# A change to a kernel

A Trainium2 kernel in Tile. Each change is traced through the code before it is run; then its result is given, and at the end why.

## The inputs

The reference program's inputs, by name, type and shape:

~~~text
x: float32 [512, 768]
src: int32 [8704]
dst: int32 [8704]
edge_type_3: int32 [8704]
edge_type_4: int32 [8704]
L0_gnn_W1: float32 [768, 6144]
L0_gnn_a_src1: float32 [8, 768]
L0_gnn_a_dst1: float32 [8, 768]
L0_gnn_b1: float32 [6144]
L0_gnn_W2: float32 [6144, 768]
L0_gnn_a_src2: float32 [1, 768]
L0_gnn_a_dst2: float32 [1, 768]
L0_gnn_b2: float32 [768]
L1_gnn_W1: float32 [3, 768, 768]
L1_gnn_q1: float32 [768, 4]
L1_gnn_k1: float32 [768, 4]
L1_gnn_b1: float32 [768]
L1_gnn_W2: float32 [3, 768, 768]
L1_gnn_q2: float32 [768, 1]
L1_gnn_k2: float32 [768, 1]
L1_gnn_b2: float32 [768]
L2_gnn_W1: float32 [4, 768, 768]
L2_gnn_root1: float32 [768, 768]
L2_gnn_b1: float32 [768]
L2_gnn_W2: float32 [4, 768, 768]
L2_gnn_root2: float32 [768, 768]
L2_gnn_b2: float32 [768]
L2_gnn_W3: float32 [4, 768, 768]
L2_gnn_root3: float32 [768, 768]
L2_gnn_b3: float32 [768]
L3_gnn_W1: float32 [768, 768]
L3_gnn_b1: float32 [768]
L3_gnn_W2: float32 [768, 768]
L3_gnn_b2: float32 [768]
~~~

## The kernel

This version passes the check below. Parts that the changes do not touch are left out, as marked.

~~~python
from contextlib import ExitStack
import concourse.bass as bass
import concourse.tile as tile
from concourse import mybir
from concourse.masks import make_identity
# ... lines 6 to 11 stand in the diff
AF = mybir.ActivationFunctionType
ALU = mybir.AluOpType
AX = mybir.AxisListType
PSUM = bass.MemoryType.PSUM
P = 128
NEG = -1.0e30
BIG = 3.0e38
# ... lines 19 to 24 stand in the diff
    N, D = a["x"].shape
    (E,) = a["src"].shape
    NB = N // P
    KC = D // P
    HD = D // 2
    NCH = E // P
    R3, R4 = a["L1_gnn_W1"].shape[0], a["L2_gnn_W1"].shape[0]
    H0, H1 = a["L0_gnn_a_src1"].shape[0], a["L1_gnn_q1"].shape[1]
    assert N == 512 and D == 768 and E % P == 0 and H1 == 4
# ... lines 34 to 42 stand in the diff
    turn = [0]
    def evacuate(dst, src):
        turn[0] += 1
        if turn[0] % 2:
# ... lines 47 to 53 stand in the diff
            t = wpool.tile([P, KC // 2, D], F32, tag="w", name=f"{name}_{j}")
            nc.sync.dma_start(t, rows[:, j * (KC // 2) : (j + 1) * (KC // 2), :])
            blocks += [t[:, c, :] for c in range(KC // 2)]
        return blocks
    def row_on_all(pool, v, name, tag, bufs=None):
# ... lines 59 to 65 stand in the diff
            e = setup.tile([P, NCH], I32, tag=name, name=f"{name}_i")
            nc.scalar.dma_start(e, a[name].rearrange("(p c) -> p c", p=P))
            edges[name] = const.tile([P, NCH], F32, tag=name, name=f"{name}_f")
            nc.vector.tensor_copy(edges[name], e)
        nc.sync.dma_start(x, a["x"].rearrange("(b p) d -> p b d", p=P))
        nkeys = max(R3, R4) * N
        keys_i = setup.tile([P, nkeys], I32, tag="keys", name="keys_i")
# ... lines 73 to 75 left out
        ident = const.tile([P, P], F32, tag="ident", name="ident")
        make_identity(nc, ident)
        eps = const.tile([P, 1], F32, tag="eps", name="eps")
        nc.vector.memset(eps, LN_EPS)
        ones = const.tile([P, 1], F32, tag="ones", name="ones")
# ... lines 81 to 83 left out
        brow = setup.tile([nrows, P], F32, tag="brow", name="brow")
        first, at = {}, 0
# ... lines 86 to 94 left out
    def bias_column(name, c):
        return bcols[:, first[name] + c : first[name] + c + 1]
# ... lines 97 to 103 left out
    def count_edges(pool, key, r):
        banks = [bank(f"cnt_{key}_{r}_{b}") for b in range(NB)]
        for c in range(NCH):
            hot_d = pool.tile([P, N], F16, tag="hot_d", name=f"hot_d_{key}_{r}_{c}")
            nc.vector.tensor_scalar(
                hot_d, keys[:, :N], edges["dst"][:, c : c + 1], None, op0=ALU.is_equal
            )
            hot_s = pool.tile([P, N], F16, tag="hot_s", name=f"hot_s_{key}_{r}_{c}")
            nc.vector.tensor_scalar(
                hot_s, keys[:, r * N : (r + 1) * N], edges[key][:, c : c + 1], None,
                op0=ALU.is_equal,
            )
            for b in range(NB):
                nc.tensor.matmul(
                    banks[b], hot_d[:, b * P : (b + 1) * P], hot_s,
                    start=(c == 0), stop=(c == NCH - 1),
                )
        return banks
    def transpose_nodes(dst, rows, b, name):
        for j in range(2):
            pt = bank(f"{name}_t{b}_{j}")
            for i in range(KC // 2):
                c = j * (KC // 2) + i
                nc.tensor.transpose(
                    pt[:, i * P : (i + 1) * P], rows[:, c * P : (c + 1) * P], ident
                )
            evacuate(
                dst[:, j * (KC // 2) : (j + 1) * (KC // 2), b * P : (b + 1) * P],
                pt[:, :HD].rearrange("p (c n) -> p c n", n=P),
            )
    def project(xT, w, b, name):
        halves = []
        for j in range(2):
            ph = bank(f"{name}_{b}_{j}")
            for k in range(KC):
                nc.tensor.matmul(
                    ph[:, :HD], xT[:, k, b * P : (b + 1) * P], w[k][:, j * HD : (j + 1) * HD],
                    start=(k == 0), stop=(k == KC - 1),
# ... lines 142 to 148 stand in the diff
        up = tmp.tile([P, N], F32, tag="elu_r", name=f"{name}_r")
        nc.scalar.activation(up, ps, AF.Relu, bias=bias)
        nc.vector.scalar_tensor_tensor(dst, ex, -1.0, up, op0=ALU.add, op1=ALU.add)
    def softmax_weights(z, mask, cnt, name):
        nc.vector.scalar_tensor_tensor(z, z, SLOPE, z, op0=ALU.mult, op1=ALU.max)
        nmax = small.tile([P, 1], F32, tag="nmax", name=f"{name}_nmax")
        nc.vector.tensor_tensor_reduce(
            out=z, in0=z, in1=mask, scale=-1.0, scalar=BIG,
            op0=ALU.add, op1=ALU.min, accum_out=nmax,
        )
        nc.scalar.activation(z, z, AF.Exp, bias=nmax, scale=-1.0)
        den = small.tile([P, 1], F32, tag="den", name=f"{name}_den")
        nc.vector.tensor_tensor_reduce(
            out=z, in0=z, in1=cnt, scale=1.0, scalar=SOFT_EPS,
            op0=ALU.mult, op1=ALU.add, accum_out=den,
        )
        nc.vector.reciprocal(den, den)
        nc.vector.tensor_scalar_mul(z, z, den)
    def transpose_weights(dst, z, b, nk, name):
        for g in range(nk // NB):
            pt = bank(f"{name}_{b}_{g}")
            for i in range(NB):
                k = g * NB + i
                nc.tensor.transpose(pt[:, i * P : (i + 1) * P], z[:, k * P : (k + 1) * P], ident)
            evacuate(
# ... lines 174 to 202 stand in the diff
                po = bank(f"{name}_o{b}_{j}")
                sl = slice(j * HD, (j + 1) * HD)
                for k in range(nk):
                    nc.tensor.matmul(
# ... lines 207 to 217 stand in the diff
            dst, packed, DIGIT * k, (1 << DIGIT) - 1,
            op0=ALU.logical_shift_right, op1=ALU.bitwise_and,
        )
    with tc.tile_pool(name="pack", bufs=1) as pack, tc.tile_pool(name="hotp", bufs=4) as hot:
        pairs = {1: (9, 1), 2: (65, 1), 3: (513, 1), 4: (241, 17), 5: (331, 99)}
        t3, t4 = types["edge_type_3"], types["edge_type_4"]
        jj = pack.tile([P, NCH], F32, tag="jj", name="jj")
        low = pack.tile([P, NCH], F32, tag="low", name="low")
        term = pack.tile([P, NCH], F32, tag="term", name="term")
        fac = [pack.tile([P, NCH], F32, tag=f"fac{i}", name=f"fac{i}") for i in range(2)]
        nc.vector.scalar_tensor_tensor(jj, t4, 3.0, t3, op0=ALU.add, op1=ALU.subtract)
        nc.vector.tensor_scalar(term, t4, float(R4 - 1), None, op0=ALU.is_lt)
        nc.vector.tensor_tensor(jj, jj, term, op=ALU.mult)
        nc.vector.tensor_scalar(term, t3, 2.0, 56.0, op0=ALU.is_equal, op1=ALU.mult)
        nc.vector.tensor_scalar(low, t3, 1.0, 7.0, op0=ALU.is_ge, op1=ALU.mult)
# ... lines 233 to 243 left out
        banks = [bank(f"pk_{b}") for b in range(NB)]
        for c in range(NCH):
            cc = slice(c, c + 1)
            hot_d = hot.tile([P, N], F16, tag="hot_d", name=f"hot_d_{c}")
            nc.vector.tensor_scalar(
                hot_d, keys[:, :N], edges["dst"][:, cc], fac[0][:, cc],
                op0=ALU.is_equal, op1=ALU.mult,
            )
            hot_s = hot.tile([P, N], F16, tag="hot_s", name=f"hot_s_{c}")
            nc.vector.tensor_scalar(
                hot_s, keys[:, :N], edges["src"][:, cc], fac[1][:, cc],
                op0=ALU.is_equal, op1=ALU.mult,
            )
            for b in range(NB):
                nc.tensor.matmul(
                    banks[b], hot_d[:, b * P : (b + 1) * P], hot_s,
# ... lines 260 to 268 stand in the diff
        total = pack.tile([P, NB, N], F32, tag="total", name="total")
        nc.vector.tensor_add(total, d[0], d[1])
        nc.vector.tensor_add(total, total, d[2])
        seen = pack.tile([P, 2], F32, tag="seen", name="seen")
        flat = total.rearrange("p b n -> p (b n)")
        nc.vector.tensor_reduce(seen[:, 0:1], flat, axis=AX.X, op=ALU.add)
        nc.vector.tensor_reduce(seen[:, 1:2], flat, axis=AX.X, op=ALU.max)
        nc.vector.tensor_scalar(
            seen[:, 1:2], seen[:, 1:2], float((1 << DIGIT) - 1), MANY, op0=ALU.is_gt, op1=ALU.mult
        )
        nc.vector.tensor_add(seen[:, 0:1], seen[:, 0:1], seen[:, 1:2])
        pf = bank("pf")
# ... lines 281 to 286 stand in the diff
        xT = node.tile([P, KC, N], F32, tag="xT", name="xT_0")
        for b in range(NB):
            transpose_nodes(xT, x[:, b, :], b, "x0")
        if fits:
            with tc.tile_pool(name="dig3", bufs=2) as work:
                packed = work.tile([P, NB, N], I32, tag="packed", name="packed3", bufs=1)
                nc.sync.dma_start(packed, packed_store)
                for r in range(R3):
                    d = work.tile([P, NB, N], I32, tag="d", name=f"d3_{r}")
                    digit(d, packed, r)
                    nc.scalar.copy(c3[:, :, r, :], d)
        else:
            with tc.tile_pool(name="hot3", bufs=4) as hot:
                for r in range(R3):
# ... lines 301 to 307 left out
        with (
            tc.tile_pool(name="l0", bufs=1) as l0,
            tc.tile_pool(name="l0_h", bufs=7) as hpool,
            tc.tile_pool(name="l0_w", bufs=2) as work,
        ):
# ... lines 313 to 316 left out
            h2 = [l0.tile([P, D], F32, tag=f"h2_{b}", name=f"h2_{b}") for b in range(NB)]
# ... lines 318 to 329 left out
            def weights(cols, name):
# ... lines 331 to 336 left out
                for b in range(NB):
                    z = work.tile([P, N], F32, tag="z", name=f"{name}_z{b}", bufs=5)
                    nc.scalar.activation(z, pk, AF.Identity, bias=cols[:, 1, b : b + 1])
                    softmax_weights(z, mask[:, b, :], ctot[:, b, :], f"{name}_{b}")
                    zs.append(z)
                return zs
            def transposed(zs, name):
                wT = work.tile([P, NB, N], F32, tag="wT", name=f"{name}_wT")
                for b in range(NB):
                    transpose_weights(wT, zs[b], b, NB, f"{name}_wt")
                return wT
            class Head:
                def __init__(self, i):
                    self.i, self.name = i, f"g{i}"
# ... lines 351 to 357 stand in the diff
                    h = hpool.tile([P, D], F32, tag="h", name=f"{self.name}_h{b}")
                    for j, ph in enumerate(project(xT, self.w, b, f"{self.name}_p")):
                        evacuate(h[:, j * HD : (j + 1) * HD], ph[:, :HD])
                    self.h.append(h)
                    score_columns(self.cols, self.rows, h, b, self.name)
                def score(self):
                    self.z = weights(self.cols, self.name)
                def aggregate(self):
                    wT = transposed(self.z, self.name)
                    self.y = []
                    for c in range(KC):
                        po = bank(f"{self.name}_o{c}")
                        for k in range(NB):
                            nc.tensor.matmul(
                                po, self.h[k][:, c * P : (c + 1) * P], wT[:, k, :],
# ... lines 373 to 382 stand in the diff
                            ph = bank(f"{self.name}_s{b}_{j}")
                            for k in range(KC):
                                nc.tensor.matmul(
                                    ph[:, :HD], self.y[k][:, b * P : (b + 1) * P], w[k][:, sl],
                                    start=(k == 0), stop=(k == KC - 1),
                                )
                            if self.i == 0:
                                evacuate(h2[b][:, sl], ph[:, :HD])
                            else:
                                nc.vector.tensor_add(h2[b][:, sl], h2[b][:, sl], ph[:, :HD])
# ... lines 393 to 395 left out
            for i in range(H0):
# ... lines 397 to 403 left out
                head.aggregate()
                if after:
                    after.project(3)
                head.second()
                head = after
            rows2 = attention_rows(a["L0_gnn_a_src2"][0], a["L0_gnn_a_dst2"][0], "g_last")
            cols2 = small.tile([P, 2, NB], F32, tag="cols", name="g_last_cols")
            for b in range(NB):
                score_columns(cols2, rows2, h2[b], b, "g_last")
# ... lines 413 to 419 stand in the diff
        with (
            tc.tile_pool(name="l1", bufs=1) as l1,
            tc.tile_pool(name="l1_w", bufs=2) as work,
        ):
            xr = [l1.tile([P, NB, D], F32, tag=f"xr{r}", name=f"xr{r}") for r in range(R3)]
            def typed_nodes(xT, w, q, k, heads, name):
                qk = l1.tile([P, KC, 2 * heads], F32, tag=f"qk{heads}", name=f"{name}_qk")
                nc.gpsimd.dma_start(qk[:, :, :heads], q.rearrange("(c p) h -> p c h", p=P))
                nc.gpsimd.dma_start(qk[:, :, heads:], k.rearrange("(c p) h -> p c h", p=P))
                cols = l1.tile([P, R3, NB, 2 * heads], F32, tag=f"cols{heads}", name=f"{name}_cols")
                def columns(r, b):
                    rT = work.tile([P, KC, P], F32, tag="rT", name=f"{name}_rT{r}_{b}")
                    transpose_nodes(rT, xr[r][:, b, :], 0, f"{name}_{r}_{b}")
                    pc = bank(f"{name}_c{r}_{b}")
                    for c in range(KC):
                        nc.tensor.matmul(
                            pc[:, : 2 * heads], rT[:, c, :], qk[:, c, :],
                            start=(c == 0), stop=(c == KC - 1),
                        )
# ... lines 439 to 445 stand in the diff
                        if late:
                            columns(*late)
                        late = r, b
                columns(*late)
                return cols
            def weights(cols, heads, h, name):
                keys_on_all = work.tile([P, R3, N], F32, tag="kk", name=f"{name}_kk", bufs=1)
                for r in range(R3):
                    pk = bank(f"{name}_k{r}")
                    for b in range(NB):
                        nc.tensor.transpose(
                            pk[:, b * P : (b + 1) * P],
                            cols[:, r, b, heads + h : heads + h + 1].to_broadcast([P, P]), ident,
# ... lines 459 to 461 left out
                for b in range(NB):
                    z = work.tile([P, R3 * N], F32, tag="z", name=f"{name}_z{b}", bufs=3)
                    for r in range(R3):
                        nc.scalar.activation(
                            z[:, r * N : (r + 1) * N], keys_on_all[:, r, :], AF.Identity,
                            bias=cols[:, r, b, h : h + 1],
                        )
                    cnt = c3[:, b].rearrange("p r n -> p (r n)")
# ... lines 470 to 474 left out
            def transposed(zs, name):
                wT = work.tile([P, NK, N], F32, tag="wT", name=f"{name}_wT", bufs=1)
# ... lines 477 to 479 left out
            cols = typed_nodes(xT, a["L1_gnn_W1"], a["L1_gnn_q1"], a["L1_gnn_k1"], H1, "r1")
            xT = node.tile([P, KC, N], F32, tag="xT", name="xT_1b")
            open_banks = {}
            def aggregate(h, wT):
                lo, hi = h * (D // H1), (h + 1) * (D // H1)
                while lo < hi:
                    c, p0 = divmod(lo, P)
                    m = min(P - p0, hi - lo)
                    if c not in open_banks:
                        open_banks[c] = bank(f"r1_o{c}")
                    for k in range(NK):
                        r, b = divmod(k, NB)
                        nc.tensor.matmul(
                            open_banks[c][p0 : p0 + m, :], xr[r][:, b, lo : lo + m], wT[:, k, :],
# ... lines 494 to 500 stand in the diff
                zs = weights(cols, H1, h + 1, f"r1_{h + 1}") if h + 1 < H1 else None
                aggregate(h, wT)
                if zs:
# ... lines 504 to 515 stand in the diff
        all_types(adj)
        for b in range(NB):
            diag = adj[:, b, b * P : (b + 1) * P]
            nc.vector.tensor_add(diag, diag, ident)
        c3_stack.close()
        with ExitStack() as l2_stack:
            l2_m = l2_stack.enter_context(tc.tile_pool(name="l2_m", bufs=1))
            mT = l2_m.tile([P, R4, NB, N], F32, tag="mT", name="mT")
            with tc.tile_pool(name="cnt4", bufs=2) as work, tc.tile_pool(name="hot4", bufs=4) as hot:
                def mean_matrix(r, cnt):
                    deg = small.tile([P, NB], F32, tag="deg", name=f"deg{r}")
                    nc.vector.tensor_reduce(deg, cnt, axis=AX.X, op=ALU.add)
                    nc.vector.tensor_scalar_max(deg, deg, 1.0)
                    nc.vector.reciprocal(deg, deg)
                    for b in range(NB):
                        nc.vector.tensor_scalar_mul(cnt[:, b, :], cnt[:, b, :], deg[:, b : b + 1])
# ... lines 532 to 557 stand in the diff
                mean_matrix(*late)
            l2 = l2_stack.enter_context(tc.tile_pool(name="l2", bufs=1))
# ... lines 560 to 566 stand in the diff
                            evacuate(hr[:, b, j * HD : (j + 1) * HD], ph[:, :HD])
                    h.append(hr)
                return h
            NK4 = R4 * NB
            cur = xT
# ... lines 572 to 578 stand in the diff
                    cs = slice(c * P, (c + 1) * P)
                    for k in range(KC):
                        nc.tensor.matmul(po, root[k][:, cs], cur[:, k, :], start=(k == 0), stop=False)
                    for k in range(NK4):
                        r, b = divmod(k, NB)
                        nc.tensor.matmul(
                            po, h[r][:, b, cs], mT[:, r, b, :], start=False, stop=(k == NK4 - 1)
                        )
                    nc.scalar.activation(
                        new[:, c, :], po, AF.Relu, bias=bias_column(f"L2_gnn_b{i}", c)
# ... lines 589 to 602 stand in the diff
            nc.scalar.activation(dinv, dinv, AF.Sqrt)
            nc.vector.reciprocal(dinv, dinv)
            for b in range(NB):
# ... lines 606 to 612 stand in the diff
                        nc.vector.tensor_scalar_mul(
                            h[:, b, j * HD : (j + 1) * HD], ph[:, :HD], dinv[:, b : b + 1]
                        )
                return h
            h = scaled_nodes(xT, a["L3_gnn_W1"], "d1")
            for b in range(NB):
                transpose_weights(aT, adj[:, b, :], b, NB, "at")
            yT = l3.tile([P, KC, N], F32, tag="yT", name="d_yT")
            for c in range(KC):
                po = bank(f"d1_o{c}")
                for k in range(NB):
                    nc.tensor.matmul(
                        po, h[:, k, c * P : (c + 1) * P], aT[:, k, :],
                        start=(k == 0), stop=(k == NB - 1),
                    )
# ... lines 628 to 639 stand in the diff
    with cmp.Else():
        layers(False)
_INS = [
    "x", "src", "dst", "edge_type_3", "edge_type_4",
    "L0_gnn_W1", "L0_gnn_a_src1", "L0_gnn_a_dst1", "L0_gnn_b1",
    "L0_gnn_W2", "L0_gnn_a_src2", "L0_gnn_a_dst2", "L0_gnn_b2",
    "L1_gnn_W1", "L1_gnn_q1", "L1_gnn_k1", "L1_gnn_b1",
# ... lines 647 to 649 left out
    "L2_gnn_W3", "L2_gnn_root3", "L2_gnn_b3",
    "L3_gnn_W1", "L3_gnn_b1", "L3_gnn_W2", "L3_gnn_b2",
# ... lines 652 to 676 left out
~~~

## The check

Each version is built for the chip and then run in the instruction-level simulator with its race detector on. The run must end, and the outputs must be finite and agree with the reference within bounds. A version can fail by a data race, a semaphore race, a deadlock, NaN or inf, wrong values, a read of memory that it has not written, or a refusal by the build. The simulator fills memory that was never written with NaN and refuses most reads of bytes that still belong to an earlier tile. Tile gives a tile its slot at its first write; tiles of one tag take their slots in the order in which the code first writes them, while other ready work may be reordered; a deadlock over slots is found when the kernel is built.

## Change 1, to the kernel above

~~~diff
--- before.py
+++ after.py
@@ -6,6 +6,7 @@
 from concourse._compat import with_exitstack
 F32 = mybir.dt.float32
 F16 = mybir.dt.float16
+F32R = mybir.dt.float32r
 I32 = mybir.dt.int32
 DIGIT = 3
 MANY = 16384.0
@@ -19,6 +20,8 @@
 SOFT_EPS = 1e-16
 LN_EPS = 1e-5
 SLOPE = 0.2
+ROUND = 1.0 - 2.0**-13
+SPLIT = 4096.0
 @with_exitstack
 def gnn_stack_kernel(ctx: ExitStack, tc: tile.TileContext, a: dict, out: bass.AP):
     nc = tc.nc
@@ -34,9 +37,7 @@
     assert R3 == 3 and R4 == 4 and E < MANY
     const = ctx.enter_context(tc.tile_pool(name="const", bufs=1))
     small = ctx.enter_context(tc.tile_pool(name="small", bufs=4))
-    wpool = ctx.enter_context(tc.tile_pool(name="weights", bufs=4))
-    node = ctx.enter_context(tc.tile_pool(name="node", bufs=1))
-    tmp = ctx.enter_context(tc.tile_pool(name="tmp", bufs=2))
+    xpool = ctx.enter_context(tc.tile_pool(name="xpool", bufs=1))
     psum = ctx.enter_context(tc.tile_pool(name="psum", bufs=8, space=PSUM))
     def bank(name):
         return psum.tile([P, 512], F32, tag="bank", name=name)
@@ -47,7 +48,7 @@
             nc.scalar.copy(dst, src)
         else:
             nc.vector.tensor_copy(dst, src)
-    def load_weight(w, name):
+    def load_weight(w, name, wpool):
         rows = w.rearrange("(c p) f -> p c f", p=P)
         blocks = []
         for j in range(2):
@@ -59,7 +60,7 @@
         t = pool.tile([P, D], F32, tag=tag, name=name, bufs=bufs)
         nc.gpsimd.dma_start(t, bass.AP(tensor=v.tensor, offset=v.offset, ap=[[0, P], [1, D]]))
         return t
-    x = node.tile([P, NB, D], F32, tag="x", name="x")
+    x = xpool.tile([P, NB, D], F32, tag="x", name="x")
     edges = {}
     with tc.tile_pool(name="setup", bufs=1) as setup:
         for name in ("src", "dst", "edge_type_3", "edge_type_4"):
@@ -142,7 +143,7 @@
                 )
             halves.append(ph)
         return halves
-    def elu(dst, ps, bias, name):
+    def elu(tmp, dst, ps, bias, name):
         ex = tmp.tile([P, N], F32, tag="elu_e", name=f"{name}_e")
         nc.vector.tensor_scalar(ex, ps, bias, 0.0, op0=ALU.add, op1=ALU.min)
         nc.scalar.activation(ex, ex, AF.Exp)
@@ -174,29 +175,30 @@
                 dst[:, g * NB : (g + 1) * NB, b * P : (b + 1) * P],
                 pt.rearrange("p (k n) -> p k n", n=P),
             )
-    def residual_with_bias(bias):
+    def residual_with_bias(tmp, bias):
         brow = row_on_all(tmp, bias, "bias_row", "row", bufs=1)
         for b in range(NB):
             nc.gpsimd.tensor_tensor(x[:, b, :], x[:, b, :], brow, op=ALU.add)
-    def add_and_norm(halves, b, name):
+    def add_and_norm(tmp, halves, b, name):
         y = tmp.tile([P, D], F32, tag="y", name=f"{name}_y{b}")
+        norm(x[:, b, :], y, halves, x[:, b, :], b, name)
+    def norm(dst, y, halves, res, b, name):
         stats = small.tile([P, 2, 6], F32, tag="stats", name=f"{name}_stats{b}")
         for j in range(2):
             half = y[:, j * HD : (j + 1) * HD]
-            nc.vector.tensor_tensor(
-                half, halves[j][:, :HD], x[:, b, j * HD : (j + 1) * HD], op=ALU.add
-            )
+            if halves:
+                nc.vector.tensor_tensor(
+                    half, halves[j][:, :HD], res[:, j * HD : (j + 1) * HD], op=ALU.add
+                )
             nc.vector.bn_stats(stats[:, j, :], half)
         mv = small.tile([P, 2], F32, tag="mv", name=f"{name}_mv{b}")
         nc.vector.bn_aggr(mv, stats)
         rstd = small.tile([P, 1], F32, tag="rstd", name=f"{name}_rstd{b}")
         nc.scalar.activation(rstd, mv[:, 1:2], AF.Sqrt, bias=eps)
         nc.vector.reciprocal(rstd, rstd)
-        nc.vector.tensor_scalar(
-            x[:, b, :], y, mv[:, 0:1], rstd, op0=ALU.subtract, op1=ALU.mult
-        )
-    def row_layer_end(lhs, rhs, nk, bias, name, extra=None, nextT=None):
-        residual_with_bias(bias)
+        nc.vector.tensor_scalar(dst, y, mv[:, 0:1], rstd, op0=ALU.subtract, op1=ALU.mult)
+    def row_layer_end(tmp, lhs, rhs, nk, bias, name, nextT=None):
+        residual_with_bias(tmp, bias)
         for b in range(NB):
             halves = []
             for j in range(2):
@@ -207,11 +209,12 @@
                         po[:, :HD], lhs(k, b), rhs(k)[:, sl], start=(k == 0), stop=(k == nk - 1)
                     )
                 halves.append(po)
-            add_and_norm(halves, b, name)
+            add_and_norm(tmp, halves, b, name)
             if nextT is not None:
                 transpose_nodes(nextT, x[:, b, :], b, f"{name}_x")
     dram = ctx.enter_context(tc.tile_pool(name="dram", bufs=1, space=bass.MemoryType.DRAM))
     packed_store = dram.tile([P, NB, N], I32, tag="packed", name="packed_store")
+    packedT_store = dram.tile([P, NB, N], I32, tag="packedT", name="packedT_store")
     flag = const.tile([1, 1], I32, tag="flag", name="flag")
     def digit(dst, packed, k):
         nc.vector.tensor_scalar(
@@ -260,9 +263,20 @@
                     start=(c == 0), stop=(c == NCH - 1),
                 )
         packed = pack.tile([P, NB, N], I32, tag="packed", name="packed")
+        packed_f = pack.tile([P, NB, N], F32, tag="packed_f", name="packed_f")
         for b in range(NB):
-            evacuate(packed[:, b, :], banks[b])
+            nc.vector.tensor_copy(packed[:, b, :], banks[b])
+            nc.scalar.copy(packed_f[:, b, :], banks[b])
         nc.sync.dma_start(packed_store, packed)
+        packedT = pack.tile([P, NB, N], I32, tag="packedT", name="packedT")
+        for k in range(NB):
+            pt = bank(f"pkt_{k}")
+            for b in range(NB):
+                nc.tensor.transpose(
+                    pt[:, b * P : (b + 1) * P], packed_f[:, b, k * P : (k + 1) * P], ident
+                )
+            nc.scalar.copy(packedT[:, k, :], pt)
+        nc.sync.dma_start(packedT_store, packedT)
         d = [pack.tile([P, NB, N], I32, tag=f"d{r}", name=f"d{r}") for r in range(R3)]
         for r in range(R3):
             digit(d[r], packed, r)
@@ -281,6 +295,10 @@
         nc.tensor.matmul(pf[:1, :1], seen[:, 0:1], ones, start=True, stop=True)
         nc.vector.tensor_copy(flag, pf[:1, :1])
     def layers(fits):
+        arm = ExitStack()
+        wpool = arm.enter_context(tc.tile_pool(name="weights", bufs=4))
+        node = arm.enter_context(tc.tile_pool(name="node", bufs=1))
+        tmp = arm.enter_context(tc.tile_pool(name="tmp", bufs=2))
         c3_stack = ExitStack()
         c3_pool = c3_stack.enter_context(tc.tile_pool(name="counts3", bufs=1, side="right"))
         c3 = c3_pool.tile([P, NB, R3, N], F32, tag="c3", name="c3")
@@ -351,7 +369,7 @@
                     self.rows = attention_rows(
                         a["L0_gnn_a_src1"][i], a["L0_gnn_a_dst1"][i], self.name
                     )
-                    self.w = load_weight(a["L0_gnn_W1"][:, i * D : (i + 1) * D], f"{self.name}_w1")
+                    self.w = load_weight(a["L0_gnn_W1"][:, i * D : (i + 1) * D], f"{self.name}_w1", wpool)
                     self.cols = small.tile([P, 2, NB], F32, tag="cols", name=f"{self.name}_cols")
                     self.h = []
                 def project(self, b):
@@ -373,10 +391,10 @@
                                 start=(k == 0), stop=(k == NB - 1),
                             )
                         y = work.tile([P, N], F32, tag="y1", name=f"{self.name}_y{c}", bufs=7)
-                        elu(y, po, bias_column("L0_gnn_b1", self.i * KC + c), f"{self.name}_elu{c}")
+                        elu(tmp, y, po, bias_column("L0_gnn_b1", self.i * KC + c), f"{self.name}_elu{c}")
                         self.y.append(y)
                 def second(self):
-                    w = load_weight(a["L0_gnn_W2"][self.i * D : (self.i + 1) * D, :], f"{self.name}_w2")
+                    w = load_weight(a["L0_gnn_W2"][self.i * D : (self.i + 1) * D, :], f"{self.name}_w2", wpool)
                     for b in range(NB):
                         for j in range(2):
                             sl = slice(j * HD, (j + 1) * HD)
@@ -413,7 +431,7 @@
             wT2 = transposed(weights(cols2, "g_last"), "g_last")
             xT = node.tile([P, KC, N], F32, tag="xT", name="xT_1")
             row_layer_end(
-                lambda k, b: wT2[:, k, b * P : (b + 1) * P], lambda k: h2[k], NB,
+                tmp, lambda k, b: wT2[:, k, b * P : (b + 1) * P], lambda k: h2[k], NB,
                 a["L0_gnn_b2"], "l0", nextT=xT,
             )
         NK = R3 * NB
@@ -439,7 +457,7 @@
                     nc.vector.tensor_copy(cols[:, r, b, :], pc[:, : 2 * heads])
                 late = None
                 for r in range(R3):
-                    wr = load_weight(w[r], f"{name}_w{r}")
+                    wr = load_weight(w[r], f"{name}_w{r}", wpool)
                     for b in range(NB):
                         for j, ph in enumerate(project(xT, wr, b, f"{name}_p{r}")):
                             evacuate(xr[r][:, b, j * HD : (j + 1) * HD], ph[:, :HD])
@@ -494,7 +512,7 @@
                             start=(k == 0), stop=(k == NK - 1),
                         )
                     if p0 + m == P:
-                        elu(xT[:, c, :], open_banks.pop(c), bias_column("L1_gnn_b1", c), f"r1_elu{c}")
+                        elu(tmp, xT[:, c, :], open_banks.pop(c), bias_column("L1_gnn_b1", c), f"r1_elu{c}")
                     lo += m
             wT = transposed(weights(cols, H1, 0, "r1_0"), "r1_0")
             for h in range(H1):
@@ -504,12 +522,17 @@
                     wT = transposed(zs, f"r1_{h + 1}")
             cols = typed_nodes(xT, a["L1_gnn_W2"], a["L1_gnn_q2"], a["L1_gnn_k2"], 1, "r2")
             wT = transposed(weights(cols, 1, 0, "r2"), "r2")
-            xT = node.tile([P, KC, N], F32, tag="xT", name="xT_2")
+            xT = None if fits else node.tile([P, KC, N], F32, tag="xT", name="xT_2")
             row_layer_end(
-                lambda k, b: wT[:, k, b * P : (b + 1) * P],
+                tmp, lambda k, b: wT[:, k, b * P : (b + 1) * P],
                 lambda k: xr[k // NB][:, k % NB, :], NK,
                 a["L1_gnn_b2"], "l1", nextT=xT,
             )
+        if fits:
+            c3_stack.close()
+            arm.close()
+            split_layers()
+            return
         adj_stack = ExitStack()
         adj_pool = adj_stack.enter_context(tc.tile_pool(name="adj", bufs=1))
         adj = adj_pool.tile([P, NB, N], F32, tag="adj", name="adj")
@@ -532,26 +555,11 @@
                     for b in range(NB):
                         transpose_weights(mT[:, r], cnt[:, b, :], b, NB, f"mt{r}")
                 late = None
-                if fits:
-                    rest = work.tile([P, NB, N], F32, tag="rest", name="rest", bufs=1)
-                    packed = work.tile([P, NB, N], I32, tag="packed", name="packed4", bufs=1)
-                    nc.sync.dma_start(packed, packed_store)
                 for r in range(R4):
                     cnt = work.tile([P, NB, N], F32, tag="cnt", name=f"cnt4_{r}")
-                    if not fits:
-                        banks = count_edges(hot, "edge_type_4", r)
-                        for b in range(NB):
-                            nc.scalar.copy(cnt[:, b, :], banks[b])
-                    elif r < R4 - 1:
-                        d = work.tile([P, NB, N], I32, tag="d", name=f"d4_{r}")
-                        digit(d, packed, R3 + r)
-                        nc.scalar.copy(cnt, d)
-                        nc.vector.tensor_sub(rest, rest if r else adj, cnt)
-                    else:
-                        cnt = rest
-                        for b in range(NB):
-                            diag = rest[:, b, b * P : (b + 1) * P]
-                            nc.vector.tensor_sub(diag, diag, ident)
+                    banks = count_edges(hot, "edge_type_4", r)
+                    for b in range(NB):
+                        nc.scalar.copy(cnt[:, b, :], banks[b])
                     if late:
                         mean_matrix(*late)
                     late = r, cnt
@@ -560,7 +568,7 @@
             def typed_nodes(xT, w, name):
                 h = []
                 for r in range(R4):
-                    wr = load_weight(w[r], f"{name}_w{r}")
+                    wr = load_weight(w[r], f"{name}_w{r}", wpool)
                     hr = l2.tile([P, NB, D], F32, tag=f"h{r}", name=f"{name}_h{r}")
                     for b in range(NB):
                         for j, ph in enumerate(project(xT, wr, b, f"{name}_p{r}")):
@@ -572,7 +580,7 @@
             for i in (1, 2):
                 name = f"c{i}"
                 h = typed_nodes(cur, a[f"L2_gnn_W{i}"], name)
-                root = load_weight(a[f"L2_gnn_root{i}"], f"{name}_root")
+                root = load_weight(a[f"L2_gnn_root{i}"], f"{name}_root", wpool)
                 new = l2.tile([P, KC, N], F32, tag=f"yT{i}", name=f"yT{i}")
                 for c in range(KC):
                     po = bank(f"{name}_o{c}")
@@ -589,14 +597,14 @@
                     )
                 cur = new
             h = typed_nodes(cur, a["L2_gnn_W3"], "c3")
-            root = load_weight(a["L2_gnn_root3"], "c3_root")
+            root = load_weight(a["L2_gnn_root3"], "c3_root", wpool)
             xT = node.tile([P, KC, N], F32, tag="xT", name="xT_3")
             def left(k, b):
                 bs = slice(b * P, (b + 1) * P)
                 return cur[:, k, bs] if k < KC else mT[:, (k - KC) // NB, (k - KC) % NB, bs]
             def right(k):
                 return root[k] if k < KC else h[(k - KC) // NB][:, (k - KC) % NB, :]
-            row_layer_end(left, right, KC + NK4, a["L2_gnn_b3"], "l2", nextT=xT)
+            row_layer_end(tmp, left, right, KC + NK4, a["L2_gnn_b3"], "l2", nextT=xT)
         with tc.tile_pool(name="l3", bufs=1) as l3:
             dinv = l3.tile([P, NB], F32, tag="dinv", name="dinv")
             nc.vector.tensor_reduce(dinv, adj, axis=AX.X, op=ALU.add)
@@ -606,7 +614,7 @@
                 nc.vector.tensor_scalar_mul(adj[:, b, :], adj[:, b, :], dinv[:, b : b + 1])
             aT = l3.tile([P, NB, N], F32, tag="aT", name="aT")
             def scaled_nodes(xT, w, name):
-                w = load_weight(w, f"{name}_w")
+                w = load_weight(w, f"{name}_w", wpool)
                 h = l3.tile([P, NB, D], F32, tag=f"{name}_h", name=f"{name}_h")
                 for b in range(NB):
                     for j, ph in enumerate(project(xT, w, b, f"{name}_p")):
@@ -628,12 +636,279 @@
                 nc.scalar.activation(yT[:, c, :], po, AF.Relu, bias=bias_column("L3_gnn_b1", c))
             h = scaled_nodes(yT, a["L3_gnn_W2"], "d2")
             row_layer_end(
-                lambda k, b: aT[:, k, b * P : (b + 1) * P], lambda k: h[:, k, :], NB,
+                tmp, lambda k, b: aT[:, k, b * P : (b + 1) * P], lambda k: h[:, k, :], NB,
                 a["L3_gnn_b2"], "l3",
             )
             for b in range(NB):
                 nc.sync.dma_start(out[b * P : (b + 1) * P, :], x[:, b, :])
         adj_stack.close()
+        arm.close()
+    cT_store = dram.tile([R4 + 1, P, NB, N], F32, tag="cT", name="cT_store")
+    def split_layers():
+        ctx2 = ExitStack()
+        split = ctx2.enter_context(tc.tile_pool(name="split", bufs=1))
+        halves2 = ctx2.enter_context(tc.tile_pool(name="halves", bufs=2))
+        raws = ctx2.enter_context(tc.tile_pool(name="raw", bufs=3))
+        weights = []
+        for i in (1, 2, 3):
+            rels = a[f"L2_gnn_W{i}"]
+            weights += [a[f"L2_gnn_root{i}"]] + [rels[r] for r in range(R4)]
+        weights += [a["L3_gnn_W1"], a["L3_gnn_W2"]]
+        units = [
+            w.rearrange("(c p) f -> p c f", p=P)[:, :, j * HD : (j + 1) * HD]
+            for w in weights for j in range(2)
+        ]
+        PIECES, AHEAD = 3, 2
+        KP = KC // PIECES
+        raw, forms, done = {}, {}, [0, 0]
+        def load_raw():
+            at = done[0]
+            if at < PIECES * len(units):
+                u, p = divmod(at, PIECES)
+                raw[at] = raws.tile([P, KP, HD], F32, tag="raw", name=f"raw{u}_{p}")
+                nc.sync.dma_start(raw[at], units[u][:, p * KP : (p + 1) * KP, :])
+                done[0] += 1
+        def split_piece():
+            at = done[1]
+            if at >= PIECES * len(units):
+                return
+            while done[0] <= min(at + AHEAD, PIECES * len(units) - 1):
+                load_raw()
+            u, p = divmod(at, PIECES)
+            if p == 0:
+                forms[u] = [
+                    halves2.tile([P, KC, HD], F32R, tag=f"w{f}", name=f"w{f}_{u}") for f in range(3)
+                ]
+            hm, lo, df = (t[:, p * KP : (p + 1) * KP, :] for t in forms[u])
+            w = raw.pop(at)
+            nc.scalar.mul(hm, w, ROUND / SPLIT)
+            nc.vector.scalar_tensor_tensor(lo, hm, -SPLIT, w, op0=ALU.mult, op1=ALU.add)
+            nc.vector.tensor_sub(df, hm, lo)
+            done[1] += 1
+        S = [split.tile([P, KC, N], F32R, tag=f"s{f}", name=f"s{f}") for f in range(3)]
+        def split_nodes(rows, b, name, relu=False):
+            for j in range(2):
+                pt = bank(f"{name}_t{b}_{j}")
+                for i in range(KC // 2):
+                    c = j * (KC // 2) + i
+                    nc.tensor.transpose(
+                        pt[:, i * P : (i + 1) * P], rows[:, c * P : (c + 1) * P], ident
+                    )
+                v = pt[:, :HD].rearrange("p (c n) -> p c n", n=P)
+                hi, lo, df = (
+                    t[:, j * (KC // 2) : (j + 1) * (KC // 2), b * P : (b + 1) * P] for t in S
+                )
+                nc.scalar.activation(hi, v, AF.Relu if relu else AF.Copy, scale=ROUND)
+                if relu:
+                    nc.vector.scalar_tensor_tensor(lo, v, 0.0, hi, op0=ALU.max, op1=ALU.subtract)
+                else:
+                    nc.vector.tensor_sub(lo, v, hi)
+                nc.vector.scalar_tensor_tensor(df, lo, SPLIT, hi, op0=ALU.mult, op1=ALU.subtract)
+        open_group = []
+        def close_group():
+            if open_group:
+                open_group.pop()()
+        unit = [0]
+        def product(evac, name, between=()):
+            u = unit[0]
+            unit[0] += 1
+            while done[1] < PIECES * (u + 1):
+                split_piece()
+            hm, lo, df = forms.pop(u)
+            for b in range(NB):
+                bs = slice(b * P, (b + 1) * P)
+                po = bank(f"{name}_{b}")
+                for k in range(KC):
+                    nc.tensor.matmul(
+                        po[:, :HD], S[0][:, k, bs], hm[:, k, :], start=(k == 0), stop=False
+                    )
+                    nc.tensor.matmul(
+                        po[:, :HD], S[1][:, k, bs], lo[:, k, :], start=False, stop=(k == KC - 1)
+                    )
+                nc.scalar.mul(po[:, :HD], po[:, :HD], SPLIT + 1.0)
+                close_group()
+                def rest(b=b, bs=bs, po=po):
+                    for k in range(KC):
+                        nc.tensor.matmul(
+                            po[:, :HD], S[2][:, k, bs], df[:, k, :],
+                            start=False, stop=(k == KC - 1), skip_group_check=True,
+                        )
+                    evac(b, po)
+                open_group.append(rest)
+                if b < len(between):
+                    between[b]()
+                if b < PIECES:
+                    split_piece()
+        def new_h(name):
+            hi = halves2.tile([P, NB, HD + 2], F32R, tag="h_hi", name=f"{name}_hi")
+            lo = halves2.tile([P, NB, HD], F32R, tag="h_lo", name=f"{name}_lo")
+            return hi, lo
+        def split_h(h, b, po, scale=None):
+            hi, lo = (t[:, b, :HD] for t in h)
+            if scale is None:
+                nc.scalar.copy(hi, po[:, :HD])
+                nc.vector.tensor_sub(lo, po[:, :HD], hi)
+            else:
+                nc.scalar.activation(hi, po[:, :HD], AF.Copy, scale=scale)
+                nc.vector.scalar_tensor_tensor(
+                    lo, po[:, :HD], scale, hi, op0=ALU.mult, op1=ALU.subtract
+                )
+        def aggregate(cT, h, b, name, ones=0):
+            po = bank(f"{name}_{b}")
+            bs = slice(b * P, (b + 1) * P)
+            for k in range(NB):
+                nc.tensor.matmul(
+                    po[:, : HD + ones], cT[:, k, bs], h[0][:, k, : HD + ones],
+                    start=(k == 0), stop=False,
+                )
+                nc.tensor.matmul(
+                    po[:, :HD], cT[:, k, bs], h[1][:, k, :], start=False, stop=(k == NB - 1)
+                )
+            return po
+        packedT = split.tile([P, NB, N], I32, tag="packedT", name="packedT_b")
+        nc.sync.dma_start(packedT, packedT_store)
+        def new_c(name):
+            return halves2.tile([P, NB, N], F32R, tag="cT", name=name)
+        def int_tile(name):
+            return halves2.tile([P, N], I32, tag=name, name=name)
+        def decode(cT, r, k):
+            v = packedT[:, k, :]
+            if r < R4 - 1:
+                d = int_tile("dig")
+                digit(d, v, R3 + r)
+                nc.scalar.copy(cT[:, k, :], d)
+            else:
+                sums = []
+                for i, (op, by) in enumerate(
+                    ((ALU.bitwise_and, 511), (ALU.logical_shift_right, 3 * DIGIT))
+                ):
+                    d = int_tile(f"dig{i}")
+                    nc.vector.tensor_scalar(d, v, by, None, op0=op)
+                    nc.vector.tensor_scalar(d, d, 73.0, None, op0=ALU.mult)
+                    digit(d, d, 2)
+                    sums.append(d)
+                nc.vector.tensor_sub(cT[:, k, :], sums[0], sums[1])
+                t = halves2.tile([P, N], F32R, tag="tot", name=f"tot{k}")
+                nc.scalar.copy(t, sums[0])
+                diag = t[:, k * P : (k + 1) * P]
+                nc.vector.tensor_add(diag, diag, ident)
+                nc.sync.dma_start(cT_store[R4, :, k, :], t.bitcast(F32))
+            if k == NB - 1:
+                nc.sync.dma_start(cT_store[r], cT.bitcast(F32))
+        acc = split.tile([P, NB, D], F32, tag="acc", name="acc")
+        deg = split.tile([P, R4, NB], F32, tag="deg", name="deg")
+        rdeg = split.tile([P, R4, NB], F32, tag="rdeg", name="rdeg")
+        dinv = split.tile([P, NB], F32, tag="dinv", name="dinv")
+        def bias_row(v, name):
+            return row_on_all(split, v, name, "brow")
+        def last_two(first, second, end):
+            first(0)
+            for b in range(NB):
+                if b + 1 < NB:
+                    first(b + 1)
+                second(b)
+                if b:
+                    end(b - 1)
+            return lambda: end(NB - 1)
+        for b in range(NB):
+            split_piece() if b < PIECES else None
+            split_nodes(x[:, b, :], b, "x2")
+        late_end = None
+        for i in (1, 2, 3):
+            name = f"c{i}"
+            brow = bias_row(a[f"L2_gnn_b{i}"], f"{name}_b")
+            cTs = {}
+            if i == 3:
+                for b in range(NB):
+                    nc.gpsimd.tensor_tensor(x[:, b, :], x[:, b, :], brow, op=ALU.add)
+            def fetch(r):
+                cTs[r] = new_c(f"{name}_cT{r}")
+                if i > 1:
+                    nc.gpsimd.dma_start(cTs[r], cT_store[r])
+            for j in range(2):
+                js = slice(j * HD, (j + 1) * HD)
+                def keep(b, po):
+                    other = x[:, b, js] if i == 3 else brow[:, js]
+                    nc.vector.tensor_add(acc[:, b, js], po[:, :HD], other)
+                product(keep, f"{name}_root{j}", [late_end] if late_end else ())
+                late_end = None
+            hs = {}
+            def agg(r, j, b):
+                js = slice(j * HD, (j + 1) * HD)
+                count = i == 1 and j == 0
+                po = aggregate(cTs[r], hs[r, j], b, f"{name}_a{r}_{j}", 2 if count else 0)
+                col = rdeg[:, r, b : b + 1]
+                if count:
+                    nc.vector.tensor_copy(deg[:, r, b : b + 1], po[:, HD : HD + 1])
+                    nc.vector.tensor_scalar_max(col, po[:, HD : HD + 1], 1.0)
+                    nc.vector.reciprocal(col, col)
+                nc.vector.scalar_tensor_tensor(
+                    acc[:, b, js], po[:, :HD], col, acc[:, b, js], op0=ALU.mult, op1=ALU.add
+                )
+            order = [(r, j) for r in range(R4) for j in range(2)]
+            for at, (r, j) in enumerate(order):
+                h = hs[r, j] = new_h(f"{name}_h{r}_{j}")
+                if i == 1 and j == 0:
+                    nc.vector.tensor_copy(h[0][:, :, HD:], ones.to_broadcast([P, NB, 2]))
+                jobs = ()
+                if j == 0 and r < 2 or j == 1 and 1 <= r < R4 - 1:
+                    to = r if j == 0 else r + 1
+                    fetch(to)
+                    if i == 1:
+                        jobs = [lambda to=to, k=k: decode(cTs[to], to, k) for k in range(NB)]
+                product(lambda b, po, h=h: split_h(h, b, po), f"{name}_p{r}_{j}", jobs)
+                if 0 < at < len(order) - 1:
+                    close_group()
+                    for b in range(NB):
+                        agg(*order[at - 1], b)
+            close_group()
+            def end(b):
+                if i < 3:
+                    split_nodes(acc[:, b, :], b, name, relu=True)
+                else:
+                    norm(x[:, b, :], acc[:, b, :], None, None, b, "l2")
+                    split_nodes(x[:, b, :], b, "x3")
+            late_end = last_two(
+                lambda b: agg(R4 - 1, 0, b), lambda b: agg(R4 - 1, 1, b), end
+            )
+        nc.vector.tensor_reduce(dinv, deg.rearrange("p r b -> p b r"), axis=AX.X, op=ALU.add)
+        nc.vector.tensor_scalar_add(dinv, dinv, 1.0)
+        nc.scalar.activation(dinv, dinv, AF.Sqrt)
+        nc.vector.reciprocal(dinv, dinv)
+        cT = new_c("d_cT")
+        nc.gpsimd.dma_start(cT, cT_store[R4])
+        for i in (1, 2):
+            name = f"d{i}"
+            brow = bias_row(a[f"L3_gnn_b{i}"], f"{name}_b")
+            if i == 2:
+                for b in range(NB):
+                    nc.gpsimd.tensor_tensor(x[:, b, :], x[:, b, :], brow, op=ALU.add)
+            hs = {}
+            def agg(j, b):
+                js = slice(j * HD, (j + 1) * HD)
+                po = aggregate(cT, hs[j], b, f"{name}_a{j}")
+                other = x[:, b, js] if i == 2 else brow[:, js]
+                nc.vector.scalar_tensor_tensor(
+                    acc[:, b, js], po[:, :HD], dinv[:, b : b + 1], other, op0=ALU.mult, op1=ALU.add
+                )
+            for j in range(2):
+                h = hs[j] = new_h(f"{name}_h{j}")
+                product(
+                    lambda b, po, h=h: split_h(h, b, po, dinv[:, b : b + 1]), f"{name}_p{j}",
+                    [late_end] if late_end else (),
+                )
+                late_end = None
+            close_group()
+            def end(b):
+                if i == 1:
+                    split_nodes(acc[:, b, :], b, name, relu=True)
+                else:
+                    y = split.tile([P, D], F32, tag="y", name=f"out_{b}", bufs=2)
+                    norm(y, acc[:, b, :], None, None, b, "l3")
+                    nc.sync.dma_start(out[b * P : (b + 1) * P, :], y)
+            late_end = last_two(lambda b: agg(0, b), lambda b: agg(1, b), end)
+        late_end()
+        ctx2.close()
     ok = nc.values_load(flag, min_val=0, max_val=1 << 24)
     with tc.If(ok == E) as cmp:
         layers(True)
~~~

### Trace

1. Hunks in order.
 - Names F32R, ROUND and SPLIT are added. `wpool`, `node` and `tmp` move from the outer context into `layers`; `x` moves to `xpool`.
 - `load_weight`, `elu`, `residual_with_bias`, `add_and_norm` and `row_layer_end` take their pool as an argument. `norm` is split out.
 - `packedT_store` (DRAM) is added. `packed_f` and `packedT` are made in `pack` with 16 more transposes.
 - `layers` opens `arm`. With `fits`, `xT` is None after layer 1, both stacks close, and `split_layers()` runs. The fitting branch of the layer 2 counts is removed.
 - `split_layers` adds tags s0-s2, packedT, acc, deg, rdeg, dinv, brow, y, w0-w2, h_hi, h_lo, cT, dig, dig0, dig1, tot and raw, `cT_store` in DRAM, and deferred closures through `open_group` and `late_end`.

2. Pack stage. `packed_f[:, b, :]` is written by ScalarE and read by the transposes: block (b, k) lands at `pt[:, b*P:(b+1)*P]`, so `packedT[:, k, :]` holds the counts transposed. Both readers of `banks[b]` are on different engines in one bank; the Trainium skill, in its PSUM page, says that such readers collide unless ordered, and Tile serializes same-bank pairs. `pack` holds about eight 8192-byte tiles, 64 KiB, while the other large pools are not open. This closes.

3. Pool closing. With `fits`, `c3_stack.close()` precedes `arm.close()`, and these sit on opposite sides. `nextT=None` skips the transpose into `xT`. `x` stays in `xpool`. Nothing in `split_layers` reads an arm tile.

4. Space in `split_layers`, bytes per partition. `split`: S 3 x 12288 = 36864, packedT 8192, acc 12288, brow 3072, y 2 x 3072 = 6144, small tiles about 200: 66760. `halves` per buffer: w 3 x 9216 = 27648, h_hi 4 x 386 x 4 = 6176, h_lo 6144, cT 8192, dig/dig0/dig1/tot 4 x 2048 = 8192: 56352, times two 112704. `raw`: 3 x 2 x 384 x 4 = 9216. Sum 188680, with `x` 12288 it is 200968. The limit is about 212992. `const` contains `keys`, whose allocation is left out, and edge columns, so the total cannot be formed exactly. The remaining bytes, about 11,900, hold `keys` and a few small tiles. No overflow is shown.

5. Arithmetic of the split product. With x = xh + xl and w = wh + wl, the first group gives xh·wh/4096 + xl·wl, scaled by 4097. The second adds (4096·xl - xh)(wh/4096 - wl). The sum is xh·wh + xl·wh + xh·wl + xl·wl. ScalarE rewrites the bank in place and the later matmuls have `start=False`. The Trainium skill's PSUM page states that engine writes leave has_written alone and that a matmul adds where the bit is set. The bits were set by the first group in that bank, so the sum accumulates.

6. Slots. Can the two `cT` slots deadlock? `fetch(0)` is at at=0, `fetch(1)` at at=2, `fetch(2)` at at=3, `fetch(3)` at at=5. cT0's last reader, `agg(0,1)`, is emitted at at=2, before `fetch(2)`. cT1's last reader, `agg(1,1)`, is emitted at at=4, before `fetch(3)`. `h`: at=3 takes the slot of at=1, read at at=2. `forms`: unit u+1 takes the slot of u-1, whose last `rest` runs in `close_group()` at b=0, ahead of `split_piece()`. All close.

7. Deferred evacuation. `open_group.append(rest)` leaves block b=3 of each product pending, and the next product's `close_group()` runs it. `rest` binds `b`, `bs` and `po` as defaults, and `evac` is the parameter of its own product call. What does the evacuator read? `keep` is

 `nc.vector.tensor_add(acc[:, b, js], po[:, :HD], other)`

 and takes `js` from the enclosing `split_layers`, not from a default. The assignment `js = slice(j * HD, (j + 1) * HD)` in the root loop rebinds that same variable.

8. By hand, i=1. j=0: js = 0:384. product root0, b=0: rest0 pending. b=1: rest0 runs, writes acc[:,0,0:384]. b=2 writes acc[:,1,0:384]. b=3 writes acc[:,2,0:384]. rest3 stays pending. j=1: js becomes 384:768 and a new `keep` is made, but both functions share the one variable. product root1, b=0: `close_group()` runs root0's rest3, whose `keep(3, po)` now uses js = 384:768 and writes acc[:,3,384:768]. Root1's own blocks 0, 1 and 2 follow, and its rest3 runs in the first relation product and overwrites acc[:,3,384:768].

9. Does anything else write acc[:,3,0:384]? In the convolution loop the only other writer is `agg`, which passes `acc[:, b, js]` as both output and input. `agg` binds its own `js`. At at=1 the call `agg(0, 0, 3)` reads acc[:,3,0:384] as in1 before any write under tile `acc`. For i=1 this is the first pass, so no earlier value exists.

10. What are those bytes? In the stack after `xpool`, `split` starts where `weights` did. acc lies at 36864 + 8192 = 45056, and block 3 starts at 54272. Earlier, weights (36864) and node `xT` (12288) ended at 49152, and `tmp` with its elu, y and row tiles lay beyond, covering 54272. So the bytes were written by an earlier tile and were never written as `acc`. Such a read is refused, rather than meeting fresh NaN.

11. Remaining places. `end` also reads `i` late. The i=2 `late_end` runs when i is 3, so it takes the `norm` branch and skips the split of block 3; the i=3 one runs with i=1 in the layer 3 loop. These would give wrong values, but later than step 9. In `product(lambda b, po, h=h: ...)` the binding is by default and is sound.

12. Weighing. The misdirected evacuation is fixed by Python's binding, so it is certain on every schedule and precedes the `late_end` faults. The forecast is a refused read of part of `acc` that was not written, in `agg(0, 0, 3)` of the first convolution; NaN would be the second reading of the same fault.

Verdict before the run: it reads memory that it has not written, or goes out of bounds (chance of passing: 4 in 100).

### Result

The version read memory that it had not written, or went out of bounds.

~~~text
RuntimeError: Attempt to read data for sbuf tensor acc_5459 (id: 795) accessed memory that's potentially conflicting with
  - r1_elu4_e_4672 (line 147, id: 732)
  - l1_y3_5427 (line 183, id: 787)
~~~

## Trying a fix

Steps 7 to 9 found it: the message's `acc_5459` is `acc`, whose block 3, first half, `agg(0, 0, 3)` reads unwritten; `r1_elu4_e_4672` and `l1_y3_5427` are earlier `tmp` tiles. `keep` must bind `js` at definition; step 11's two `end` functions need `i` and `name` likewise.

~~~diff
--- before.py
+++ after.py
@@ -828,5 +828,5 @@
             for j in range(2):
                 js = slice(j * HD, (j + 1) * HD)
-                def keep(b, po):
+                def keep(b, po, js=js):
                     other = x[:, b, js] if i == 3 else brow[:, js]
                     nc.vector.tensor_add(acc[:, b, js], po[:, :HD], other)
@@ -863,5 +863,5 @@
                         agg(*order[at - 1], b)
             close_group()
-            def end(b):
+            def end(b, i=i, name=name):
                 if i < 3:
                     split_nodes(acc[:, b, :], b, name, relu=True)
@@ -900,5 +900,5 @@
                 late_end = None
             close_group()
-            def end(b):
+            def end(b, i=i, name=name):
                 if i == 1:
                     split_nodes(acc[:, b, :], b, name, relu=True)
~~~

With `js` bound, the pending `rest` of `root0` fills `acc[:, 3, 0:384]` before `agg(0, 0, 3)` reads it. With `i` bound, each deferred `late_end` takes its own branch, so block 3 of `S` is split after every convolution and normalised only after the third. No tile, slot or byte is added. The remaining risk is a later fault that the refused read hid, in the float32r products or the decoded counts; a pass is more likely. Chance of passing: 77 in 100.

The patched version passed the check.

The check passed, so the refused read is gone, and the later fault that the forecast allowed for did not show. The patch cures the fault: `js=js` fixes which half the pending callback fills. It writes no wait into the code and gives up no part of the change. The two `end` hunks, sound by the code, were run together with `keep`, so no run proves either alone. The try's "step 11's two `end` functions need `i` and `name` likewise" is false: step 11 speaks only of the `end` in the convolution loop, and `name` goes only into tile names, so binding `i` is enough. The patched version was not run on a chip.

## Why change 1 failed

The deciding rule is Python's: a closure looks up a free variable when it is called, not when it is defined. The rule shows in the code; the message supplies only the refusal. Before the change, callers such as `second` evacuated each bank in the iteration that filled it, so no slice could move in between.

A chip would compute wrong values too (not run): the code drops root0's product and bias for block 3 and adds stale bytes.

The trace in hindsight. Steps 7 to 9 decided it. Step 11 is false in "skips the split of block 3": the else branch also calls `split_nodes(x[:, b, :], b, "x3")`, so block 3 is split from a normalized `x`, not from relu of `acc`. Step 7 is false in "the next product's `close_group()` runs it" for "each product": the relation products at positions 1 to 7 are closed by explicit `close_group()` calls, and so is the second product of each layer 3 pass. Step 6's "at b=0" is false for the same products: their last `rest` has already run before the next product starts, so the slot order that step 6 concludes still holds. Step 2's "about eight 8192-byte tiles, 64 KiB" is seven printed, 57344 bytes. Step 4 rested partly on left-out lines about `keys`; the build got through, which settles space and the slot question of step 6. Step 10's byte offsets are not confirmed, since the message gives no addresses. Step 11 also leaves out the second `end`: the layer 3 `late_end` made at i=1 runs when i is 2, so it would normalize block 3 and store it to `out` instead of splitting it. The patched version lacks these late reads of `i`, through `i=i`.

To carry over. When a change defers callbacks past a loop iteration, list each variable the callback takes from the enclosing function and check its value when the callback runs, especially for the last block left pending.
